# A change to a kernel

A Trainium2 kernel in raw Bass. Each change is traced through the code before it is run; then its result is given, and at the end why.

## The inputs

From the reference program:

~~~python
kernel_name = 'mk_adj_resnorm_d2_adj_r2_09f9ec'
~~~

The reference program's inputs, by name, type and shape:

~~~text
x: float32 [128, 128, 512]
adj: float32 [128, 128]
L0_gnn_W_lang: float32 [512, 512]
L0_gnn_W_grav: float32 [512, 512]
L0_gnn_W_V: float32 [512, 512]
L0_gnn_W_O: float32 [512, 512]
L0_gnn_gate_logit: float32 []
L0_gnn_log_sigma: float32 []
L1_gnn_bias: float32 [512]
~~~

## The kernel

This version passes the check below. Lines that stand in the diff are not repeated here, as marked.

~~~python
from contextlib import ExitStack
import concourse.bass as bass
from concourse import mybir
ALU = mybir.AluOpType
ACT = mybir.ActivationFunctionType
F32 = mybir.dt.float32
F32R = mybir.dt.float32r
P = 128
GROUP = 4
EPS = 1e-8
LN_EPS = 1e-5
def build(nc, xt_d, x_d, adj_d, wlang_d, wgrav_d, wv_d, wot_d, gate_d, sigma_d, bias_d, out_d):
    B, N, D = x_d.shape
    C = D // P
    GROUPS = B // GROUP
    LOOPS = (GROUPS - 4) // 2
    PAIR = 2 * GROUP
    assert N == P and C == GROUP and GROUPS % 2 == 0 and LOOPS >= 1
    row_at = [sum(C - k for k in range(d)) for d in range(C)]
    BLOCKS = sum(C - k for k in range(C))
    with ExitStack() as ctx:
        def sb(name, shape, dt=F32):
            return ctx.enter_context(nc.sbuf_tensor(name, shape, dt))
        def bank(name):
            return ctx.enter_context(nc.psum_tensor(name, [P, 512], F32))
        def sem(name):
            return ctx.enter_context(nc.semaphore(name))
        u_w = sb("u_w", [P, 2, 2, BLOCKS, P], F32R)
        vo_w = sb("vo_w", [P, 2, C, D], F32R)
        xt = sb("xt", [P, 2, C, GROUP * P])
        xn = sb("xn", [P, 2, GROUP, D])
        ht = sb("ht", [P, 2, 2, C, GROUP, P], F32R)
        hu = sb("hu", [P, 2, 2, C, GROUP, 2, P], F32R)
        v = sb("v", [P, 2, 2, D], F32R)
        x1 = sb("x1", [P, 2, 2, D], F32R)
        kt = sb("kt", [P, 2, 2, P], F32R)
        w1 = sb("w1", [P, 2, P], F32R)
        p_sb = sb("p_sb", [P, 2, 2 * P])
        scores = sb("scores", [P, 2 * P])
        near = sb("near", [P, P])
        gauss = sb("gauss", [P, P])
        edges = sb("edges", [P, 2, 2, P])
        kmix = sb("kmix", [P, P])
        kmat = sb("kmat", [P, P])
        res1 = sb("res1", [P, D])
        x1f = sb("x1f", [P, D])
        res2 = sb("res2", [P, 2, D])
        y = sb("y", [P, 2, D])
        half_sq = sb("half_sq", [P, 2, 2])
        sq_floor = sb("sq_floor", [P, 2])
        inv_norm = sb("inv_norm", [P, 2])
        exp_bias = sb("exp_bias", [P, 2])
        degree = sb("degree", [P, 2, 2])
        floored = sb("floored", [P, 2, 2])
        recip = sb("recip", [P, 2, 2])
        share = sb("share", [P, 2, 2])
        coef = sb("coef", [P, 2, 2])
        stats = sb("stats", [P, 2, 6])
        moments = sb("moments", [P, 2, 2, 2])
        var_eps = sb("var_eps", [P, 2, 2])
        rstd = sb("rstd", [P, 2, 2])
        shift = sb("shift", [P, 2])
        ident = sb("ident", [P, P])
        adj = sb("adj", [P, P])
        mask = sb("mask", [P, P])
        w1f = sb("w1f", [P, 2, P])
        bias = sb("bias", [P, D])
        powers = sb("powers", [P, 2, 2])
# ... lines 69 to 75 stand in the diff
        adj_in, small_in = sem("adj_in"), sem("small_in")
        xt_in = [sem("xt_in0"), sem("xt_in1")]
        xn_in = [sem("xn_in0"), sem("xn_in1")]
        stored = [sem("stored0"), sem("stored1")]
        ident_set, consts_set, mask_set = sem("ident_set"), sem("consts_set"), sem("mask_set")
        w_hi, w_lo = sem("w_hi"), sem("w_lo")
        products = sem("products")
        prod_hi, prod_lo = sem("prod_hi"), sem("prod_lo")
# ... lines 84 to 91 stand in the diff
        turned = sem("turned")
        scores_set, near_set, gauss_arg, gauss_exp = sem("scores_set"), sem("near_set"), sem("gauss_arg"), sem("gauss_exp")
        edges_l, edges_g = sem("edges_l"), sem("edges_g")
        deg_floor, deg_recip, coef_set = sem("deg_floor"), sem("deg_recip"), sem("coef_set")
        mix_l, k_set = sem("mix_l"), sem("k_set")
        kt_mm, kt_hi, kt_lo = sem("kt_mm"), sem("kt_hi"), sem("kt_lo")
        kv_mm, res1_set, stats1, moments1 = sem("kv_mm"), sem("res1_set"), sem("stats1"), sem("moments1")
        x1_set, x1_hi, x1_lo = sem("x1_set"), sem("x1_hi"), sem("x1_lo")
        l1_mm, res2_set, stats2, moments2 = sem("l1_mm"), sem("res2_set"), sem("stats2"), sem("moments2")
        var_set, rstd_set, shift_set, y_set = sem("var_set"), sem("rstd_set"), sem("shift_set"), sem("y_set")
        xt_groups = xt_d
        xn_groups = x_d.rearrange("(g b) n d -> g n b d", b=GROUP)
        w_raw = [xt[:, 0], xt[:, 1], xn[:, 0], xn[:, 1]]
        w_dram = [wlang_d, wgrav_d, wv_d, wot_d]
        hu_flat = [hu[:, k].rearrange("p g c b l n -> p (g c b l n)") for k in range(2)]
        def w_split(part, k, e):
# ... lines 108 to 114 stand in the diff
            if kind == "vo":
                return banks[d][:, :], [vo_w[:, part, d, :] for part in range(2)], D
            width = (C - d) * P
            parts = [u_w[:, part, n, row_at[d]:row_at[d] + C - d, :].rearrange("p k n -> p (k n)")
                     for part in range(2)]
            return banks[d][:, 0:width], parts, width
# ... lines 121 to 128 stand in the diff
        def run(eng, slot):
            counts = range(B + 2 * C)
# ... lines 131 to 140 stand in the diff
        def _(sp):
            for k in range(4):
                sp.dma_start(w_raw[k], w_dram[k].rearrange("(e p) d -> p e d", p=P)).then_inc(w_in[k], 16)
            sp.wait_ge(w_lo, C)
            sp.dma_start(xt[:, 0], xt_groups[0]).then_inc(xt_in[0], 16)
            sp.wait_ge(w_lo, 2 * C)
            sp.dma_start(xt[:, 1], xt_groups[1]).then_inc(xt_in[1], 16)
            sp.wait_ge(w_lo, 3 * C)
# ... lines 149 to 169 stand in the diff
        @block.tensor
        def _(pe):
            for n, (left, right, banks, kind) in enumerate(PRODUCTS):
                if n == 2:
                    pe.wait_ge(prod_lo, C)
                for e in range(C):
                    pe.wait_ge(w_lo, right * C + e + 1)
                    for d in range(C):
                        out, _, width = product_row(n, d)
                        for a, b in PASSES:
                            mm = pe.matmul(out, w_split(a, left, e)[:, d * P:(d + 1) * P],
                                           w_split(b, right, e)[:, D - width:D],
# ... lines 182 to 197 stand in the diff
                        mm = pe.matmul(v_ps[:, :], ht[:, a, (m // GROUP) % 2, c, m % GROUP, :], vo_w[:, b, c, :],
# ... lines 199 to 214 stand in the diff
            pe.wait_ge(w1_lo, 1)
            def slot(m, t, n):
# ... lines 217 to 224 stand in the diff
                                           hu[:, b, (m // GROUP) % 2, c, m % GROUP, :, :],
# ... lines 226 to 232 stand in the diff
                    for a, b in PASSES:
# ... lines 234 to 246 stand in the diff
                    if m >= 2:
                        pe.wait_ge(res1_set, n[m - 1])
                    for a, b in PASSES:
# ... lines 250 to 267 stand in the diff
            run(pe, slot)
        @block.scalar
        def _(act):
            act.dma_start(adj[:, :], adj_d).then_inc(adj_in, 16)
            act.dma_start(gate, gate_d.partition_broadcast(P)).then_inc(small_in, 16)
            act.dma_start(log_sigma, sigma_d.partition_broadcast(P)).then_inc(small_in, 16)
            act.dma_start(bias[:, :], bias_d.partition_broadcast(P)).then_inc(small_in, 16)
            def split_weight(k):
                for e in range(C):
                    if e == 0:
                        act.wait_ge(w_in[k], 16)
                    act.activation(w_split(0, k, e), w_raw[k][:, e, :], ACT.Copy).then_inc(w_hi, 1)
            def split_product(n):
                act.wait_ge(products, n + 1)
                for d in range(C):
                    ps, (hi, _), width = product_row(n, d)
                    if n < 2:
                        act.activation(hi[:, 0:P], ps[:, 0:P], ACT.Copy, scale=0.5)
                        if width > P:
                            act.activation(hi[:, P:width], ps[:, P:width], ACT.Copy)
                    else:
                        act.activation(hi, ps, ACT.Copy)
                    act.drain().then_inc(prod_hi, 1)
            def split_ht(m):
                raw, (hi, _) = raw_chunk(m)
                act.activation(hi, raw, ACT.Copy).then_inc(ht_hi, 1)
            split_weight(0)
            split_weight(1)
            split_product(0)
            split_weight(2)
            split_weight(3)
            act.wait_ge(small_in, 48)
            act.activation(e_gate, gate, ACT.Exp, scale=-1.0).then_inc(gate_exp, 1)
            act.activation(sigma, log_sigma, ACT.Exp).then_inc(gate_exp, 1)
# ... lines 302 to 351 stand in the diff
            def rest(out, full, hi):
                return dve.tensor_tensor(out, full, hi.bitcast(F32), ALU.subtract)
            def split_weight(k):
                for e in range(C):
                    dve.wait_ge(w_hi, k * C + e + 1)
                    rest(w_split(1, k, e), w_raw[k][:, e, :], w_split(0, k, e)).then_inc(w_lo, 1)
            def split_product(n):
                for d in range(C):
                    dve.wait_ge(prod_hi, n * C + d + 1)
                    ps, (hi, lo), width = product_row(n, d)
                    if n < 2:
                        last = dve.scalar_tensor_tensor(lo[:, 0:P], ps[:, 0:P], 0.5, hi[:, 0:P].bitcast(F32),
                                                        ALU.mult, ALU.subtract)
                        if width > P:
                            last = rest(lo[:, P:width], ps[:, P:width], hi[:, P:width])
                    else:
                        last = rest(lo, ps, hi)
                    last.then_inc(prod_lo, 1)
            dve.wait_ge(adj_in, 16)
            dve.tensor_tensor(w1f[:, 0, :], adj[:, :], adj[:, :], ALU.mult).then_inc(w1_sum, 1)
            dve.wait_ge(w1_sum, 1)
            dve.wait_ge(ident_set, 3)
            dve.tensor_tensor(w1f[:, 1, :], w1f[:, 0, :], ident[:, :], ALU.add).then_inc(w1_sum, 1)
            split_weight(0)
            split_weight(1)
            split_product(0)
            split_weight(2)
            split_weight(3)
            dve.wait_ge(w1_hi, 1)
            rest(w1[:, 1, :], w1f[:, 1, :], w1[:, 0, :]).then_inc(w1_lo, 1)
            dve.wait_ge(gate_exp, 2)
            dve.tensor_scalar(one_e, e_gate, 1.0, None, ALU.add).then_inc(gate_ops, 1)
            dve.tensor_tensor(sig_sq[:, :], sigma, sigma, ALU.mult).then_inc(gate_ops, 1)
            dve.wait_ge(gate_ops, 2)
            dve.reciprocal(w_l, one_e).then_inc(gate_ops, 1)
            dve.reciprocal(inv_s2, sig_sq[:, :]).then_inc(gate_ops, 1)
            dve.wait_ge(gate_ops, 4)
            dve.tensor_scalar(neg_inv_s2, inv_s2, -1.0, None, ALU.mult).then_inc(gate_ops, 1)
            for k in range(2):
                dve.tensor_scalar(share[:, k, 1:2], w_l, -1.0, 1.0, ALU.mult, ALU.add).then_inc(gate_ops, 1)
# ... lines 392 to 401 stand in the diff
                s = s_ps[m % 2]
                if m < B:
                    dve.wait_ge(v_hi, n[m + 1])
                    rest(v[:, 1, m % 2, :], v_ps[:, :], v[:, 0, m % 2, :]).then_inc(v_lo, 1)
                if 1 <= m <= B:
                    dve.wait_ge(coef_set, n[m])
                    dve.tensor_scalar(kmix[:, :], edges[:, q, 0, :], coef[:, q, 0:1], None, ALU.mult).then_inc(mix_l, 1)
                if m < B:
                    dve.wait_ge(p_out, n[m + 1])
                    dve.tensor_tensor_reduce(scores[:, 0:P], p_sb[:, m % 2, 0:P], ident[:, :], 1.0, 0.0,
                                             ALU.mult, ALU.add, half_sq[:, m % 2, 0:1])
                if 1 <= m <= B:
                    dve.wait_ge(mix_l, n[m])
                    dve.scalar_tensor_tensor(kmat[:, :], edges[:, q, 1, :], coef[:, q, 1:2], kmix[:, :],
                                             ALU.mult, ALU.add).then_inc(k_set, 1)
# ... lines 417 to 453 stand in the diff
                    dve.tensor_tensor(scores[:, :], s[:, 0:2 * P], p_sb[:, m % 2, :], ALU.add).then_inc(scores_set, 1)
                    dve.tensor_tensor(edges[:, m % 2, 1, :], s[:, 2 * P:3 * P], mask[:, :], ALU.mult).then_inc(near_set, 1)
                    dve.wait_ge(scores_set, n[m + 1])
                    dve.tensor_tensor(near[:, :], scores[:, P:2 * P], s[:, 3 * P:4 * P], ALU.subtract).then_inc(gauss_arg, 1)
# ... lines 458 to 475 stand in the diff
            pool.memset(ident[:, :], 0.0).then_inc(ident_set, 1)
            pool.memset(powers[:, 0, :], -0.5).then_inc(consts_set, 1)
            pool.memset(powers[:, 1, :], -1.0).then_inc(consts_set, 1)
            pool.wait_ge(ident_set, 1)
            pool.affine_select(out=ident[:, :], in_=ident[:, :], compare_op=ALU.not_equal, fill=1.0, base=0,
                               pattern=[[-1, P]], channel_multiplier=1).then_inc(ident_set, 2)
            pool.wait_ge(adj_in, 16)
            pool.affine_select(out=mask[:, :], in_=adj[:, :], compare_op=ALU.not_equal, fill=0.0, base=0,
                               pattern=[[-1, P]], channel_multiplier=1).then_inc(mask_set, 1)
# ... lines 485 to 497 stand in the diff
                    pool.tensor_scalar(sq_floor[:, p:p + 1], half_sq[:, p, 0:1], 2.0, EPS * EPS,
                                       ALU.mult, ALU.max).then_inc(floor_set, 1)
                    pool.wait_ge(floor_set, n[m + 1])
                    pool.tensor_tensor(inv_norm[:, p:p + 1], sq_floor[:, p:p + 1], powers[:, 0, 0:1],
                                       ALU.pow).then_inc(norm_set, 1)
                    pool.tensor_scalar(exp_bias[:, p:p + 1], half_sq[:, p, 1:2], neg_inv_s2, None,
                                       ALU.mult).then_inc(bias_set, 1)
# ... lines 505 to 528 stand in the diff
                    pool.tensor_scalar(floored[:, p, 0:1], degree[:, p, 0:1], inv_norm[:, p:p + 1], EPS,
                                       ALU.mult, ALU.max)
                    pool.wait_ge(ident_set, 1)
                    pool.wait_ge(edges_g, n[m + 1])
                    pool.tensor_scalar(floored[:, p, 1:2], degree[:, p, 1:2], EPS, None, ALU.max).then_inc(deg_floor, 1)
                    pool.wait_ge(deg_floor, n[m + 1])
                    pool.tensor_tensor(recip[:, p, :], floored[:, p, :], powers[:, 1, :], ALU.pow).then_inc(deg_recip, 1)
                    pool.wait_ge(deg_recip, n[m + 1])
                    pool.wait_ge(share_set, n[m + 1])
                    pool.tensor_tensor(coef[:, p, :], recip[:, p, :], share[:, p, :], ALU.mult).then_inc(coef_set, 1)
            run(pool, slot)
def kernel(x, adj, L0_gnn_W_lang, L0_gnn_W_grav, L0_gnn_W_V, L0_gnn_W_O, L0_gnn_gate_logit, L0_gnn_log_sigma,
           L1_gnn_bias):
    import numpy as np
    import concourse.bacc as bacc
    from concourse.bass_utils import run_bass_kernel_spmd
    x = np.asarray(x)
    batch, nodes, dim = x.shape
    xt = x.reshape(batch // GROUP, GROUP, nodes, dim // P, P).transpose(0, 4, 3, 1, 2)
    arrays = {
        "xt_dram": np.ascontiguousarray(xt).reshape(batch // GROUP, P, dim // P, GROUP * nodes),
        "x_dram": np.ascontiguousarray(x),
        "adj_dram": np.ascontiguousarray(adj),
        "w_lang_dram": np.ascontiguousarray(L0_gnn_W_lang),
        "w_grav_dram": np.ascontiguousarray(L0_gnn_W_grav),
        "w_v_dram": np.ascontiguousarray(L0_gnn_W_V),
        "w_ot_dram": np.ascontiguousarray(np.asarray(L0_gnn_W_O).T),
        "gate_dram": np.asarray(L0_gnn_gate_logit).reshape(1),
        "sigma_dram": np.asarray(L0_gnn_log_sigma).reshape(1),
        "bias_dram": np.ascontiguousarray(L1_gnn_bias),
    }
    nc = bacc.Bacc("TRN2", target_bir_lowering=False, num_devices=1)
    ins = [nc.dram_tensor(name, a.shape, mybir.dt.from_np(a.dtype), kind="ExternalInput").ap()
           for name, a in arrays.items()]
    out = nc.dram_tensor("out_dram", x.shape, mybir.dt.from_np(x.dtype), kind="ExternalOutput").ap()
    build(nc, *ins, out)
    result = run_bass_kernel_spmd(nc, [arrays], core_ids=[0])
    return result.results[0]["out_dram"]
~~~

## The check

Each version is built for the chip and then run in the instruction-level simulator with its race detector on. The run must end, and the outputs must be finite and agree with the reference within bounds. A version can fail by a data race, a semaphore race, a deadlock, NaN or inf, wrong values, a read of memory that it has not written, or a refusal by the build. The simulator fills memory that was never written with NaN and refuses most reads of bytes that still belong to an earlier tile.

## Change 1, to the kernel above

~~~diff
--- before.py
+++ after.py
@@ -69,7 +69,7 @@
         gates = sb("gates", [P, 8])
         gate, log_sigma, e_gate, sigma, one_e, w_l, inv_s2, neg_inv_s2 = (gates[:, k:k + 1] for k in range(8))
         sig_sq = sb("sig_sq", [P, 1])
-        v_ps, hul_ps, hug_ps = bank("v_ps"), bank("hul_ps"), bank("hug_ps")
+        v_ps, hu_ps = bank("v_ps"), [bank("hua_ps"), bank("hub_ps")]
         s_ps = [bank("s0_ps"), bank("s1_ps")]
         kv_ps, l1_ps, setup_ps = bank("kv_ps"), bank("l1_ps"), bank("setup_ps")
         w_in = [sem(f"w_in{k}") for k in range(4)]
@@ -84,8 +84,7 @@
         gate_exp, gate_ops = sem("gate_exp"), sem("gate_ops")
         w1_sum, w1_hi, w1_lo = sem("w1_sum"), sem("w1_hi"), sem("w1_lo")
         ht_hi, ht_lo = sem("ht_hi"), sem("ht_lo")
-        hul_mm, hul_hi, hul_lo = sem("hul_mm"), sem("hul_hi"), sem("hul_lo")
-        hug_mm, hug_hi, hug_lo = sem("hug_mm"), sem("hug_hi"), sem("hug_lo")
+        hu_mm, hu_hi, hu_lo = ([sem(f"hu{k}_{what}") for k in range(2)] for what in ("mm", "hi", "lo"))
         v_mm, v_hi, v_lo = sem("v_mm"), sem("v_hi"), sem("v_lo")
         p_mm, p_out, diag = sem("p_mm"), sem("p_out"), sem("diag")
         floor_set, norm_set, bias_set, share_set = sem("floor_set"), sem("norm_set"), sem("bias_set"), sem("share_set")
@@ -108,7 +107,7 @@
             at = (k * C + e) * D
             return hu_flat[part][:, at:at + D]
         set_a = [kv_ps, l1_ps, s_ps[0], s_ps[1]]
-        set_b = [v_ps, hul_ps, hug_ps, setup_ps]
+        set_b = [v_ps, hu_ps[0], hu_ps[1], setup_ps]
         PRODUCTS = [(0, 0, set_a, "l"), (1, 1, set_b, "g"), (2, 3, set_a, "vo")]
         def product_row(n, d):
             left, right, banks, kind = PRODUCTS[n]
@@ -121,8 +120,15 @@
         def raw_chunk(m):
             g, c = (m // C) % 2, m % C
             return xt[:, g, c, :], [ht[:, part, g, c, :, :].rearrange("p b n -> p (b n)") for part in range(2)]
-        def hu_chunk(part, m, kind):
-            return hu[:, part, (m // C) % 2, m % C, :, kind, :]
+        UNITS = [((0, 1), (0, 2)), ((1, 1), (1, 2)), ((0, 0), (0, 3)), ((1, 0), (1, 3))]
+        def unit(m, k):
+            kind, c = UNITS[m % C][k]
+            return kind, c, m - m % C + c + 1
+        def hu_out(part, m, k):
+            kind, c, _ = unit(m, k)
+            return hu[:, part, (m // C) % 2, c, :, kind, :]
+        def ht_chunks(m):
+            return [q for q in {C - 1: (m + 5, m + 6, m + 7), 0: (m + 7,)}.get(m % C, ()) if q < B]
         def by_graph(ap):
             return ap.rearrange("p (b n) -> p b n", n=P)
         PASSES = ((0, 0), (0, 1), (1, 0))
@@ -131,10 +137,10 @@
             for m in range(GROUP):
                 slot(m, 0, counts)
             with eng.Fori(0, LOOPS) as t:
-                n = {k: eng.snap(eng.to_reg(k + PAIR * t), min_val=k, max_val=k + PAIR * (LOOPS - 1)) for k in range(GROUP - 2, GROUP + PAIR + 6)}
+                n = {k: eng.snap(eng.to_reg(k + PAIR * t), min_val=k, max_val=k + PAIR * (LOOPS - 1)) for k in range(GROUP - 3, GROUP + PAIR + 9)}
                 for m in range(GROUP, GROUP + PAIR):
                     slot(m, t, n)
-            for m in range(GROUP + PAIR * LOOPS, B + 2):
+            for m in range(GROUP + PAIR * LOOPS, B + 3):
                 slot(m, 0, counts)
         block = ctx.enter_context(nc.Block())
         @block.sync
@@ -149,21 +155,20 @@
             sp.dma_start(xn[:, 0], xn_groups[0]).then_inc(xn_in[0], 16)
             sp.wait_ge(w_lo, 4 * C)
             sp.dma_start(xn[:, 1], xn_groups[1]).then_inc(xn_in[1], 16)
+            sp.wait_ge(ht_lo, C)
+            sp.dma_start(xt[:, 0], xt_groups[2]).then_inc(xt_in[0], 16)
             def slot(m, t, n):
-                if m == 0:
-                    sp.wait_ge(ht_lo, C)
-                    sp.dma_start(xt[:, 0], xt_groups[2]).then_inc(xt_in[0], 16)
-                group = (m + 5) // C + 2
-                if m % C == 2 and group < GROUPS:
-                    sp.wait_ge(ht_lo, n[m + 6])
+                group = m // C + 3
+                if m % C == 0 and group < GROUPS:
+                    sp.wait_ge(ht_lo, n[m + 8])
                     sp.dma_start(xt[:, group % 2], xt_groups[group + 2 * t]).then_inc(xt_in[group % 2], 16)
                 group = m // C + 1
                 if m % C == 0 and 2 <= group < GROUPS:
                     sp.wait_ge(res1_set, n[m])
                     sp.dma_start(xn[:, group % 2], xn_groups[group + 2 * t]).then_inc(xn_in[group % 2], 16)
-                if m >= 2:
-                    sp.wait_ge(y_set, n[m - 1])
-                    sp.dma_start(out_d[m - 2 + PAIR * t], y[:, m % 2, :]).then_inc(stored[m % 2], 16)
+                if m >= 3:
+                    sp.wait_ge(y_set, n[m - 2])
+                    sp.dma_start(out_d[m - 3 + PAIR * t], y[:, (m - 3) % 2, :]).then_inc(stored[(m - 3) % 2], 16)
             run(sp, slot)
             for k in range(2):
                 sp.wait_ge(stored[k], 16 * (B // 2))
@@ -182,16 +187,15 @@
                                            start=(e == 0 and (a, b) == PASSES[0]),
                                            stop=(e == C - 1 and (a, b) == PASSES[-1]))
                 mm.then_inc(products, 1)
-            def project(bank_ps, kind, m):
-                d_out = m % C
-                _, (hi, lo) = raw_chunk(m)
-                for d in range(d_out + 1):
-                    _, moving = raw_chunk(m - d_out + d)
+            def project(m, k):
+                kind, c, _ = unit(m, k)
+                for d in range(c + 1):
                     for a, b in PASSES:
-                        mm = pe.matmul(bank_ps[:, :], u_w[:, a, kind, row_at[d] + d_out - d, :], moving[b],
+                        mm = pe.matmul(hu_ps[k][:, :], u_w[:, a, kind, row_at[d] + c - d, :],
+                                       ht[:, b, (m // C) % 2, d, :, :],
                                        start=(d == 0 and (a, b) == PASSES[0]),
-                                       stop=(d == d_out and (a, b) == PASSES[-1]))
-                return mm
+                                       stop=(d == c and (a, b) == PASSES[-1]))
+                mm.then_inc(hu_mm[k], 1)
             def values(m):
                 for c in range(C):
                     for a, b in PASSES:
@@ -199,16 +203,13 @@
                                        start=(c == 0 and (a, b) == PASSES[0]),
                                        stop=(c == C - 1 and (a, b) == PASSES[-1]))
                 return mm
+            pe.wait_ge(prod_lo, 2 * C)
             for m in range(C):
-                pe.wait_ge(ht_lo, m + 1)
-                if m == 0:
-                    pe.wait_ge(prod_lo, 2 * C)
-                else:
-                    pe.wait_ge(hul_lo, m)
-                project(hul_ps, 0, m).then_inc(hul_mm, 1)
-                if m > 0:
-                    pe.wait_ge(hug_lo, m)
-                project(hug_ps, 1, m).then_inc(hug_mm, 1)
+                for k in range(2):
+                    pe.wait_ge(ht_lo, unit(m, k)[2])
+                    if m > 0:
+                        pe.wait_ge(hu_lo[k], m)
+                    project(m, k)
             pe.wait_ge(prod_lo, 3 * C)
             values(0).then_inc(v_mm, 1)
             pe.wait_ge(ident_set, 3)
@@ -217,8 +218,8 @@
                 s = s_ps[m % 2]
                 if m < B:
                     if m % GROUP == 0:
-                        pe.wait_ge(hul_lo, n[m + GROUP])
-                        pe.wait_ge(hug_lo, n[m + GROUP])
+                        pe.wait_ge(hu_lo[0], n[m + GROUP])
+                        pe.wait_ge(hu_lo[1], n[m + GROUP])
                     for c in range(C):
                         for a, b in PASSES:
                             mm = pe.matmul(s[:, 0:2 * P], ht[:, a, (m // GROUP) % 2, c, m % GROUP, :],
@@ -226,7 +227,18 @@
                                            start=(c == 0 and (a, b) == PASSES[0]),
                                            stop=(c == C - 1 and (a, b) == PASSES[-1]))
                     mm.then_inc(p_mm, 1)
-                if m >= 2:
+                if m < B - GROUP:
+                    pe.wait_ge(ht_lo, n[unit(m + C, 0)[2]])
+                    pe.wait_ge(hu_lo[0], n[m + 4])
+                    project(m + C, 0)
+                if 1 <= m <= B:
+                    pe.wait_ge(k_set, n[m])
+                    pe.transpose(s_ps[(m - 1) % 2][:, 0:P], kmat[:, :], ident[:, :]).then_inc(kt_mm, 1)
+                if m < B - GROUP:
+                    pe.wait_ge(ht_lo, n[unit(m + C, 1)[2]])
+                    pe.wait_ge(hu_lo[1], n[m + 4])
+                    project(m + C, 1)
+                if 2 <= m <= B + 1:
                     pe.wait_ge(x1_lo, n[m - 1])
                     if m >= 3:
                         pe.wait_ge(res2_set, n[m - 2])
@@ -234,13 +246,15 @@
                         mm = pe.matmul(l1_ps[:, :], w1[:, a, :], x1[:, b, m % 2, :],
                                        start=(a, b) == PASSES[0], stop=(a, b) == PASSES[-1])
                     mm.then_inc(l1_mm, 1)
-                if 1 <= m <= B:
-                    pe.wait_ge(k_set, n[m])
-                    pe.transpose(s_ps[(m - 1) % 2][:, 0:P], kmat[:, :], ident[:, :]).then_inc(kt_mm, 1)
-                if m < B - GROUP:
-                    pe.wait_ge(ht_lo, n[m + 5])
-                    pe.wait_ge(hul_lo, n[m + 4])
-                    project(hul_ps, 0, m + C).then_inc(hul_mm, 1)
+                if m < B:
+                    pe.wait_ge(p_out, n[m + 1])
+                    pe.transpose(s[:, 0:P], p_sb[:, m % 2, 0:P], ident[:, :])
+                    pe.transpose(s[:, P:2 * P], p_sb[:, m % 2, P:2 * P], ident[:, :])
+                    pe.wait_ge(diag, n[m + 1])
+                    pe.transpose(s[:, 3 * P:4 * P], half_sq[:, m % 2, 1:2].broadcast_to([P, P]), ident[:, :])
+                    pe.wait_ge(norm_set, n[m + 1])
+                    pe.transpose(s[:, 2 * P:3 * P], inv_norm[:, m % 2:m % 2 + 1].broadcast_to([P, P]),
+                                 ident[:, :]).then_inc(turned, 1)
                 if 1 <= m <= B:
                     pe.wait_ge(kt_lo, n[m])
                     pe.wait_ge(v_lo, n[m])
@@ -250,18 +264,6 @@
                         mm = pe.matmul(kv_ps[:, :], kt[:, a, (m - 1) % 2, :], v[:, b, (m - 1) % 2, :],
                                        start=(a, b) == PASSES[0], stop=(a, b) == PASSES[-1])
                     mm.then_inc(kv_mm, 1)
-                if m < B - GROUP:
-                    pe.wait_ge(hug_lo, n[m + 4])
-                    project(hug_ps, 1, m + C).then_inc(hug_mm, 1)
-                if m < B:
-                    pe.wait_ge(p_out, n[m + 1])
-                    pe.transpose(s[:, 0:P], p_sb[:, m % 2, 0:P], ident[:, :])
-                    pe.transpose(s[:, P:2 * P], p_sb[:, m % 2, P:2 * P], ident[:, :])
-                    pe.wait_ge(diag, n[m + 1])
-                    pe.transpose(s[:, 3 * P:4 * P], half_sq[:, m % 2, 1:2].broadcast_to([P, P]), ident[:, :])
-                    pe.wait_ge(norm_set, n[m + 1])
-                    pe.transpose(s[:, 2 * P:3 * P], inv_norm[:, m % 2:m % 2 + 1].broadcast_to([P, P]),
-                                 ident[:, :]).then_inc(turned, 1)
                 if m + 1 < B:
                     pe.wait_ge(v_lo, n[m + 1])
                     values(m + 1).then_inc(v_mm, 1)
@@ -302,50 +304,51 @@
             act.wait_ge(w1_sum, 2)
             act.activation(w1[:, 0, :], w1f[:, 1, :], ACT.Copy).then_inc(w1_hi, 1)
             act.wait_ge(xt_in[0], 16)
-            for m in range(C):
-                split_ht(m)
+            for q in range(C):
+                split_ht(q)
             split_product(1)
             act.wait_ge(xt_in[1], 16)
-            split_ht(C)
+            for q in ht_chunks(-1):
+                split_ht(q)
             split_product(2)
             for m in range(C):
-                act.wait_ge(hul_mm, m + 1)
-                act.activation(hu_chunk(0, m, 0), by_graph(hul_ps[:, :]), ACT.Copy).then_inc(hul_hi, 1)
-                act.wait_ge(hug_mm, m + 1)
-                act.activation(hu_chunk(0, m, 1), by_graph(hug_ps[:, :]), ACT.Copy).then_inc(hug_hi, 1)
+                for k in range(2):
+                    act.wait_ge(hu_mm[k], m + 1)
+                    act.activation(hu_out(0, m, k), by_graph(hu_ps[k][:, :]), ACT.Copy).then_inc(hu_hi[k], 1)
             def slot(m, t, n):
                 if m < B:
                     act.wait_ge(v_mm, n[m + 1])
                     act.activation(v[:, 0, m % 2, :], v_ps[:, :], ACT.Copy).then_inc(v_hi, 1)
                     act.wait_ge(p_mm, n[m + 1])
                     act.activation(p_sb[:, m % 2, :], s_ps[m % 2][:, 0:2 * P], ACT.Copy).then_inc(p_out, 1)
+                if m >= 3:
+                    act.wait_ge(shift_set, n[m - 2])
+                    if m > 3:
+                        act.wait_ge(stored[(m - 3) % 2], 16 * ((m - 3) // 2) + 16 * GROUP * t)
+                    act.activation(y[:, (m - 3) % 2, :], res2[:, (m - 3) % 2, :], ACT.Identity,
+                                   scale=rstd[:, m % 2, 1:2], bias=shift[:, m % 2:m % 2 + 1]).then_inc(y_set, 1)
+                if m < B - GROUP:
+                    act.wait_ge(hu_mm[0], n[m + 5])
+                    act.activation(hu_out(0, m + C, 0), by_graph(hu_ps[0][:, :]), ACT.Copy).then_inc(hu_hi[0], 1)
                 if 1 <= m <= B:
                     act.wait_ge(kt_mm, n[m])
                     act.activation(kt[:, 0, (m - 1) % 2, :], s_ps[(m - 1) % 2][:, 0:P], ACT.Copy).then_inc(kt_hi, 1)
-                if m + 5 < B:
-                    if (m + 5) % C == 0:
-                        group = (m + 5) // C
+                for q in ht_chunks(m):
+                    if q % C == 0:
+                        group = q // C
                         act.wait_ge(xt_in[group % 2], 16 * (group // 2 + 1) + 16 * t)
-                    split_ht(m + 5)
+                    split_ht(q)
+                if 2 <= m <= B + 1:
+                    act.wait_ge(x1_set, n[m - 1])
+                    act.activation(x1[:, 0, m % 2, :], x1f[:, :], ACT.Copy).then_inc(x1_hi, 1)
                 if m < B - GROUP:
-                    act.wait_ge(hul_mm, n[m + 5])
-                    act.activation(hu_chunk(0, m + C, 0), by_graph(hul_ps[:, :]), ACT.Copy).then_inc(hul_hi, 1)
-                    act.wait_ge(hug_mm, n[m + 5])
-                    act.activation(hu_chunk(0, m + C, 1), by_graph(hug_ps[:, :]), ACT.Copy).then_inc(hug_hi, 1)
-                if m >= 2:
-                    act.wait_ge(shift_set, n[m - 1])
-                    if m >= 4:
-                        act.wait_ge(stored[m % 2], 16 * (m // 2 - 1) + 16 * GROUP * t)
-                    act.activation(y[:, m % 2, :], res2[:, m % 2, :], ACT.Identity, scale=rstd[:, m % 2, 1:2],
-                                   bias=shift[:, m % 2:m % 2 + 1]).then_inc(y_set, 1)
+                    act.wait_ge(hu_mm[1], n[m + 5])
+                    act.activation(hu_out(0, m + C, 1), by_graph(hu_ps[1][:, :]), ACT.Copy).then_inc(hu_hi[1], 1)
                 if m < B:
                     act.wait_ge(gauss_arg, n[m + 1])
                     act.wait_ge(bias_set, n[m + 1])
                     act.activation(gauss[:, :], near[:, :], ACT.Exp, scale=inv_s2,
                                    bias=exp_bias[:, m % 2:m % 2 + 1]).then_inc(gauss_exp, 1)
-                if 1 <= m <= B:
-                    act.wait_ge(x1_set, n[m])
-                    act.activation(x1[:, 0, (m - 1) % 2, :], x1f[:, :], ACT.Copy).then_inc(x1_hi, 1)
             run(act, slot)
         @block.vector
         def _(dve):
@@ -392,10 +395,9 @@
             split_product(1)
             split_product(2)
             for m in range(C):
-                dve.wait_ge(hul_hi, m + 1)
-                rest(hu_chunk(1, m, 0), by_graph(hul_ps[:, :]), hu_chunk(0, m, 0)).then_inc(hul_lo, 1)
-                dve.wait_ge(hug_hi, m + 1)
-                rest(hu_chunk(1, m, 1), by_graph(hug_ps[:, :]), hu_chunk(0, m, 1)).then_inc(hug_lo, 1)
+                for k in range(2):
+                    dve.wait_ge(hu_hi[k], m + 1)
+                    rest(hu_out(1, m, k), by_graph(hu_ps[k][:, :]), hu_out(0, m, k)).then_inc(hu_lo[k], 1)
             dve.wait_ge(mask_set, 1)
             def slot(m, t, n):
                 q = (m - 1) % 2
@@ -417,37 +419,25 @@
                 if m < B:
                     dve.tensor_tensor_reduce(scores[:, P:2 * P], p_sb[:, m % 2, P:2 * P], ident[:, :], 1.0, 0.0,
                                              ALU.mult, ALU.add, half_sq[:, m % 2, 1:2]).then_inc(diag, 1)
-                if m >= 2:
+                if 2 <= m <= B + 1:
+                    dve.wait_ge(rstd_set, n[m - 1])
+                    dve.tensor_scalar(x1f[:, :], res1[:, :], moments[:, m % 2, 0, 0:1], rstd[:, m % 2, 0:1],
+                                      ALU.subtract, ALU.mult).then_inc(x1_set, 1)
+                if m < B - GROUP:
+                    dve.wait_ge(hu_hi[0], n[m + 5])
+                    rest(hu_out(1, m + C, 0), by_graph(hu_ps[0][:, :]), hu_out(0, m + C, 0)).then_inc(hu_lo[0], 1)
+                if 1 <= m <= B:
+                    dve.wait_ge(kt_hi, n[m])
+                    rest(kt[:, 1, q, :], s_ps[q][:, 0:P], kt[:, 0, q, :]).then_inc(kt_lo, 1)
+                if 2 <= m <= B + 1:
+                    dve.wait_ge(x1_hi, n[m - 1])
+                    rest(x1[:, 1, m % 2, :], x1f[:, :], x1[:, 0, m % 2, :]).then_inc(x1_lo, 1)
+                if m < B - GROUP:
+                    dve.wait_ge(hu_hi[1], n[m + 5])
+                    rest(hu_out(1, m + C, 1), by_graph(hu_ps[1][:, :]), hu_out(0, m + C, 1)).then_inc(hu_lo[1], 1)
+                if 2 <= m <= B + 1:
                     dve.wait_ge(l1_mm, n[m - 1])
                     dve.tensor_tensor(res2[:, m % 2, :], l1_ps[:, :], bias[:, :], ALU.add).then_inc(res2_set, 1)
-                if 1 <= m <= B:
-                    dve.wait_ge(kt_hi, n[m])
-                    rest(kt[:, 1, q, :], s_ps[q][:, 0:P], kt[:, 0, q, :]).then_inc(kt_lo, 1)
-                if m >= 2:
-                    dve.wait_ge(res2_set, n[m - 1])
-                    dve.bn_stats(stats[:, 1, :], res2[:, m % 2, :]).then_inc(stats2, 1)
-                if m < B - GROUP:
-                    dve.wait_ge(hul_hi, n[m + 5])
-                    rest(hu_chunk(1, m + C, 0), by_graph(hul_ps[:, :]), hu_chunk(0, m + C, 0)).then_inc(hul_lo, 1)
-                if m >= 2:
-                    dve.wait_ge(ident_set, 1)
-                    dve.wait_ge(stats2, n[m - 1])
-                    dve.bn_aggr(moments[:, m % 2, 1, :], stats[:, 1, :]).then_inc(moments2, 1)
-                if 1 <= m <= B:
-                    dve.wait_ge(kv_mm, n[m])
-                    if (m - 1) % GROUP == 0:
-                        group = (m - 1) // GROUP
-                        dve.wait_ge(xn_in[group % 2], 16 * (group // 2 + 1) + 16 * t)
-                    dve.tensor_tensor(res1[:, :], kv_ps[:, :], xn[:, ((m - 1) // GROUP) % 2, (m - 1) % GROUP, :],
-                                      ALU.add).then_inc(res1_set, 1)
-                    dve.wait_ge(res1_set, n[m])
-                    dve.bn_stats(stats[:, 0, :], res1[:, :]).then_inc(stats1, 1)
-                    dve.wait_ge(ident_set, 1)
-                    dve.wait_ge(stats1, n[m])
-                    dve.bn_aggr(moments[:, m % 2, 0, :], stats[:, 0, :]).then_inc(moments1, 1)
-                if m < B - GROUP:
-                    dve.wait_ge(hug_hi, n[m + 5])
-                    rest(hu_chunk(1, m + C, 1), by_graph(hug_ps[:, :]), hu_chunk(0, m + C, 1)).then_inc(hug_lo, 1)
                 if m < B:
                     dve.wait_ge(turned, n[m + 1])
                     dve.wait_ge(diag, n[m + 1])
@@ -458,18 +448,32 @@
                     dve.wait_ge(near_set, n[m + 1])
                     dve.scalar_tensor_tensor(edges[:, m % 2, 0, :], scores[:, 0:P], 0.0, edges[:, m % 2, 1, :],
                                              ALU.max, ALU.mult, accum_out=degree[:, m % 2, 0:1]).then_inc(edges_l, 1)
-                if 1 <= m <= B:
-                    dve.wait_ge(rstd_set, n[m])
-                    dve.tensor_scalar(x1f[:, :], res1[:, :], moments[:, m % 2, 0, 0:1], rstd[:, m % 2, 0:1],
-                                      ALU.subtract, ALU.mult).then_inc(x1_set, 1)
+                if 2 <= m <= B + 1:
+                    dve.wait_ge(res2_set, n[m - 1])
+                    dve.bn_stats(stats[:, 1, :], res2[:, m % 2, :]).then_inc(stats2, 1)
+                if 1 <= m <= B:
+                    dve.wait_ge(kv_mm, n[m])
+                    if (m - 1) % GROUP == 0:
+                        group = (m - 1) // GROUP
+                        dve.wait_ge(xn_in[group % 2], 16 * (group // 2 + 1) + 16 * t)
+                    dve.tensor_tensor(res1[:, :], kv_ps[:, :], xn[:, ((m - 1) // GROUP) % 2, (m - 1) % GROUP, :],
+                                      ALU.add).then_inc(res1_set, 1)
                 if m < B:
                     dve.wait_ge(gauss_exp, n[m + 1])
                     dve.wait_ge(edges_l, n[m + 1])
                     dve.scalar_tensor_tensor(edges[:, m % 2, 1, :], gauss[:, :], 1.0, mask[:, :],
                                              ALU.min, ALU.mult, accum_out=degree[:, m % 2, 1:2]).then_inc(edges_g, 1)
                 if 1 <= m <= B:
-                    dve.wait_ge(x1_hi, n[m])
-                    rest(x1[:, 1, q, :], x1f[:, :], x1[:, 0, q, :]).then_inc(x1_lo, 1)
+                    dve.wait_ge(res1_set, n[m])
+                    dve.bn_stats(stats[:, 0, :], res1[:, :]).then_inc(stats1, 1)
+                if 2 <= m <= B + 1:
+                    dve.wait_ge(ident_set, 1)
+                    dve.wait_ge(stats2, n[m - 1])
+                    dve.bn_aggr(moments[:, (m + 1) % 2, 1, :], stats[:, 1, :]).then_inc(moments2, 1)
+                if 1 <= m <= B:
+                    dve.wait_ge(ident_set, 1)
+                    dve.wait_ge(stats1, n[m])
+                    dve.bn_aggr(moments[:, (m + 1) % 2, 0, :], stats[:, 0, :]).then_inc(moments1, 1)
             run(dve, slot)
         @block.gpsimd
         def _(pool):
@@ -485,13 +489,28 @@
             def split_ht(m):
                 raw, (hi, lo) = raw_chunk(m)
                 pool.tensor_tensor(lo, raw, hi.bitcast(F32), ALU.subtract).then_inc(ht_lo, 1)
-            for m in range(C + 1):
-                pool.wait_ge(ht_hi, m + 1)
-                split_ht(m)
+            for q in [*range(C), *ht_chunks(-1)]:
+                pool.wait_ge(ht_hi, q + 1)
+                split_ht(q)
             pool.wait_ge(consts_set, 2)
             pool.wait_ge(gate_ops, 7)
             def slot(m, t, n):
                 p = m % 2
+                if m >= 2:
+                    a, b = (0 if m <= B + 1 else 1), (2 if m >= 3 else 1)
+                    pool.wait_ge(ident_set, 1)
+                    if m <= B + 1:
+                        pool.wait_ge(moments1, n[m - 1])
+                    if m >= 3:
+                        pool.wait_ge(moments2, n[m - 2])
+                    pool.tensor_scalar(var_eps[:, p, a:b], moments[:, p, a:b, 1], LN_EPS, None, ALU.add).then_inc(var_set, 1)
+                    pool.wait_ge(var_set, n[m - 1])
+                    pool.tensor_tensor(rstd[:, p, a:b], var_eps[:, p, a:b], powers[:, 0, a:b], ALU.pow).then_inc(rstd_set, 1)
+                if m >= 3:
+                    pool.wait_ge(ident_set, 1)
+                    pool.wait_ge(rstd_set, n[m - 1])
+                    pool.tensor_scalar(shift[:, p:p + 1], moments[:, p, 1, 0:1], -1.0, rstd[:, p, 1:2],
+                                       ALU.mult, ALU.mult).then_inc(shift_set, 1)
                 if m < B:
                     pool.wait_ge(ident_set, 1)
                     pool.wait_ge(diag, n[m + 1])
@@ -505,24 +524,9 @@
                     pool.wait_ge(ident_set, 1)
                     pool.wait_ge(norm_set, n[m + 1])
                     pool.tensor_scalar(share[:, p, 0:1], inv_norm[:, p:p + 1], w_l, None, ALU.mult).then_inc(share_set, 1)
-                if m + 5 < B:
-                    pool.wait_ge(ht_hi, n[m + 6])
-                    split_ht(m + 5)
-                if m >= 1:
-                    a, b = (0 if m <= B else 1), (2 if m >= 2 else 1)
-                    pool.wait_ge(ident_set, 1)
-                    if m <= B:
-                        pool.wait_ge(moments1, n[m])
-                    if m >= 2:
-                        pool.wait_ge(moments2, n[m - 1])
-                    pool.tensor_scalar(var_eps[:, p, a:b], moments[:, p, a:b, 1], LN_EPS, None, ALU.add).then_inc(var_set, 1)
-                    pool.wait_ge(var_set, n[m])
-                    pool.tensor_tensor(rstd[:, p, a:b], var_eps[:, p, a:b], powers[:, 0, a:b], ALU.pow).then_inc(rstd_set, 1)
-                if m >= 2:
-                    pool.wait_ge(ident_set, 1)
-                    pool.wait_ge(rstd_set, n[m])
-                    pool.tensor_scalar(shift[:, p:p + 1], moments[:, p, 1, 0:1], -1.0, rstd[:, p, 1:2],
-                                       ALU.mult, ALU.mult).then_inc(shift_set, 1)
+                for q in ht_chunks(m):
+                    pool.wait_ge(ht_hi, n[q + 1])
+                    split_ht(q)
                 if m < B:
                     pool.wait_ge(ident_set, 1)
                     pool.wait_ge(edges_l, n[m + 1])
~~~

### Trace

1. The hunks in order.
- PSUM names: `hul_ps`, `hug_ps` become `hu_ps[0..1]`; semaphores become `hu_mm/hi/lo[k]`; `set_b` follows.
- `UNITS`, `unit`, `hu_out`, `ht_chunks` replace `hu_chunk`; units now mix kind and chunk.
- `run`: register keys 1..20 in place of 2..17; the tail goes to slot B+2.
- SP: xt group 2 moves before the slots, xt prefetch at `m % C == 0`, stores one slot later (`m - 3`).
- PE: new `project`, new preamble, slot order p, project 0, kt, project 1, l1, turns, kv, values.
- ACT: y at slot m for graph m-3, hu evacuations apart, ht in bursts, x1 one slot later.
- DVE: reordered; x1f, x1 low, moments parity `(m + 1) % 2`.
- Pool: rstd and shift move to the slot's head, ht splits in bursts.

2. Banks. v, hua, hub, s0, s1, kv, l1 and setup make 8, each 512 fp32 (2 KiB), the whole of PSUM as the Trainium skill gives it (8 banks of 2 KiB). No SBUF tensor is added. `project` passes `ht[:, b, g, d, :, :]` (4 x 128) as moving operand against a flat 512 output; the p matmul likewise gives a 2 x 128 operand to a flat 256 output, so element counts agree.

3. Unit coverage. k=0 gives (0,1),(1,1),(0,0),(1,0); k=1 gives (0,2),(1,2),(0,3),(1,3). All eight kind/chunk pairs of a group occur once. `project` sums d = 0..c with row `row_at[d] + c - d`, which matches the former `d_out - d`. The p matmul at a group start waits for `hu_lo[k]` at `n[m + GROUP]`, for example 4 at m=0, when units 0..3 of each k are done.

4. Is ht ready for each unit? At m=4 the unit of project(8,0) is c=1, key 10; chunks 8, 9, 10 are split in slot 3, so `ht_lo` reaches 11 there. k=1 needs c=2, key 11: met. At m=6, k=1 has c=3, key 12; chunk 11 is split in slot 4. The sequence is 4,5,6 before the slots, 7 in slot 0, 8..10 in slot 3, 11 in slot 4: no gap or repeat.

5. Could a burst overwrite an ht buffer still read? Chunk 8 reuses the buffer of group 0 in slot 3. Graph 3's p matmul is its last reader there, values(3) being in slot 2. ACT has passed `act.wait_ge(p_mm, n[m + 1])`, value 4, earlier in that slot, and Pool follows `ht_hi`. In a loop trip, m=7 and chunk 12 give the same with `p_mm` 8+8t.

6. xt. Group 2 loads after `ht_lo` 4. Slot 0 loads group 3 after `ht_lo` 8 (chunks 4..7 consumed). In the loop m=4 and m=8 load groups 4+2t and 5+2t with counts 12 and 16; the last trip reaches GROUPS-1. The tail starts at B-12, where the group equals GROUPS, so nothing is loaded. ACT's wait for q=12 is 32+16t on `xt_in[1]`: the second load at t=0. Correct.

7. Register keys. In the loop m=4..11. The smallest key is `n[m - 2]` = 2, the largest `n[q + 1]` with q=18, that is 19. Both lie in 1..20. The largest real chunk is 18+8(LOOPS-1) = B-6, so the static `q < B` does not mislead. The skill states no limit on these registers; 20 live ones against 16 is a small residual risk.

8. hu. Project(m+C) waits for `hu_lo[k]` at m+4, which covers all earlier units of that bank, and DVE reads follow `hu_hi`, so ACT and DVE never share the bank in time. The hu buffer rewritten at slot 4 belongs to group 2 and was last read by p(3); ACT has passed `p_mm` 5. In the preamble hu also holds the weight splits; ACT writes it after `hu_mm`, which PE raises after all products, and the skill says matmuls complete in program order.

9. Moments parity. DVE slot m writes `moments[:, (m + 1) % 2, ...]`; Pool slot m+1 and x1f in slot m+1 read parity (m+1)%2. Pool slot 2 reads only layer 0 (b=1); slot 3 reads both; slot B+2 reads a=1 only, written in slot B+1. Counts: `moments1` m-1, `moments2` m-2, `var_set` and `rstd_set` m-1 (first in slot 2), `shift_set` m-2 (first in slot 3). All agree.
Can DVE in slot m+1 overwrite moments that Pool's shift of slot m still reads? x1f in slot m+1 has waited for `rstd_set` n[m], which Pool raises after that shift. Closed, also at m=B.

10. res1 and x1f are single buffers. x1f in slot m reads res1 of graph m-2 before the slot's res1 write; between them DVE waits for `x1_hi`, which follows `x1_set`. ACT's read of x1f also precedes that wait, so the next x1f write is ordered after it.

11. res2 has less slack now. ACT y in slot m reads parity (m-3)%2, and DVE rewrites it in slot m+1. Before this DVE waits for `x1_hi` n[m], raised by ACT's x1 of slot m+1, behind y of slot m on a queue the skill calls strict FIFO. The last rewrite is in slot B+1, ordered by `x1_hi` B.
rstd and shift read by y in slot m are rewritten by Pool in slot m+2 after `moments1` or `moments2` of DVE slot m+1, which lies behind that same `x1_hi`.

12. y and stores. Graph j=m-3 waits for 16*(j//2), plus 64t; eight graphs per trip give four stores per parity, so 64 is right. At m=4 the value is 0 and the buffer is fresh. The last store is graph B-1 in slot B+2, and the final wait is 16*(B//2) each. One store per parity is in flight.

13. s banks and kv. The kt transpose in bank (m-1)%2 follows `k_set` n[m], after DVE's reads of that bank in slot m-1. p(m+1) reuses that bank after kv's `kt_lo` n[m]. The turns write bank m%2 after `p_out`. l1 waits for `res2_set` m-2; kv still precedes values, so the v rewrite behind `v_mm` remains ordered.

14. Deadlock within a slot. Pool's rstd needs only DVE slot m-1. DVE: k_set, diag, x1f, hu 0, kt low, x1 low, hu 1, res2, turned. ACT: p, y, hu 0, kt, ht, x1, hu 1, gauss. PE: p, project 0, kt, project 1, l1, turns, kv. Each wait points to an earlier position: l1 needs x1 low, turns need diag and norm, and gauss needs the DVE lines after the turns. Pool's norm stands before its ht splits, so `turned` does not hang on a burst. SP's slot-0 wait for `ht_lo` 8 needs only Pool slot 0. No cycle appears.

15. Weighing. Counts, parity and trips close on every path traced. The riskiest new access is DVE's res2 write one slot after y reads it; `dve.wait_ge(x1_hi, n[m - 1])` closes it. The residue is register pressure and unprinted lines. The forecast is that the version passes.

Verdict before the run: it passes the check (chance of passing: 88 in 100).

### Result

The version passed the check.

## Why change 1 passed

A near version deadlocked:

~~~text
DeadlockException: Deadlock detected!
simulate(): machine quiescent with 9 timeline(s) still parked — deadlock:
  Core 0: PE waits for PL, PL waits for ACT, ACT waits for PE.
  The program has branches, so an instruction said to be still to come may never run.
  Core 0: PE is stuck at I-545 (EventSemaphore, just before kernel.py:194): ht_lo (Sem126) is 6 and must be >= 7. PL I-3959 (TensorTensor, kernel.py:491) would add 1, but PL is stuck at it; 17 more instructions would add to it.
[cut]
~~~

From that version to this one (the hunks that bear on the fault; 3 others are left out):

~~~diff
--- before.py
+++ after.py
@@ -129,5 +129,5 @@
             return hu[:, part, (m // C) % 2, c, :, kind, :]
         def ht_chunks(m):
-            return [q for q in {C - 1: (m + 5, m + 6), 0: (m + 6,), 1: (m + 6,)}.get(m % C, ()) if q < B]
+            return [q for q in {C - 1: (m + 5, m + 6, m + 7), 0: (m + 7,)}.get(m % C, ()) if q < B]
         def by_graph(ap):
             return ap.rearrange("p (b n) -> p b n", n=P)
@@ -334,4 +334,9 @@
                     act.wait_ge(kt_mm, n[m])
                     act.activation(kt[:, 0, (m - 1) % 2, :], s_ps[(m - 1) % 2][:, 0:P], ACT.Copy).then_inc(kt_hi, 1)
+                for q in ht_chunks(m):
+                    if q % C == 0:
+                        group = q // C
+                        act.wait_ge(xt_in[group % 2], 16 * (group // 2 + 1) + 16 * t)
+                    split_ht(q)
                 if 2 <= m <= B + 1:
                     act.wait_ge(x1_set, n[m - 1])
@@ -340,9 +345,4 @@
                     act.wait_ge(hu_mm[1], n[m + 5])
                     act.activation(hu_out(0, m + C, 1), by_graph(hu_ps[1][:, :]), ACT.Copy).then_inc(hu_hi[1], 1)
-                for q in ht_chunks(m):
-                    if q % C == 0:
-                        group = q // C
-                        act.wait_ge(xt_in[group % 2], 16 * (group // 2 + 1) + 16 * t)
-                    split_ht(q)
                 if m < B:
                     act.wait_ge(gauss_arg, n[m + 1])
~~~

The deciding dependence is PE's wait for ht chunks before `project(m + C, 1)`. In slot 0, `unit(4, 1)` is chunk 2, so the key is 4 + 2 + 1 = 7: chunk 6 must already be split.

The passing code makes `ht_chunks(-1)` give 4, 5, 6, so chunk 6 is split before any slot. In steady state slot 3 splits 8, 9, 10, while slot 4 needs key 11. ACT's splits also stand before its wait on `hu_mm[1]`.

The near version split only 4 and 5 beforehand and left 6 to slot 0, behind `act.wait_ge(hu_mm[1], n[m + 5])`. The message prints that ring: PE needs `ht_lo` 7 and finds 6, Pool sits at a TensorTensor that would add 1, and ACT waits for PE. Likely these are `project(4, 1)`, `split_ht(6)` and the `hu_mm[1]` wait, since the message does not name that wait.

The rule comes from code and message: on an in-order queue, work that a peer needs must not stand behind a wait that the peer can meet only after it has that work. By the code, either the new `ht_chunks` or the moved block alone breaks the ring (not run).

Apart from this, `if m > 3:` keeps the `stored` wait at m = 4, where its value is 64t and so matters in later trips; no message here bears on it. The simulator pass settles nothing about the chip.

The trace in hindsight. The forecast was right. Step 4 decided it: chunks "4,5,6 before the slots", with keys 10 and 11 at slot 4 met by slot 3; step 14 adds ACT's order, ht before hu 1. No step misjudges an order, but step 12's "At m=4 the value is 0 and the buffer is fresh" holds only at t = 0: in later trips the value is 64t and the buffer has been used. The result settles the doubt in step 7 about 20 registers in place of 16 for this build, and the unprinted lines in the simulator. Step 14 did not set out the ring from `ht_lo` through `hu_mm[1]`, but its order list together with step 4 closes it. Step 11's res2 access, named as the riskiest, is sound, and the near version's message does not point to it.

To carry over. When a change moves production of chunks between slots, compute for each consumer the slot in which its chunk is made, and check that the producer's queue holds no wait on that consumer before it.
